# A change to a kernel

A Trainium2 kernel in raw Bass. Each change is traced through the code before it is run; then its result is given, and at the end why.

## The inputs

From the reference program:

~~~python
kernel_name = 'mk_xattn_ffn_d1_seqx_r8_d8a6bd'
~~~

The reference program's inputs, by name, type and shape:

~~~text
x: float32 [4, 512, 128]
ctx_1024: float32 [4, 154, 128]
mask_SxS2_ik0: int32 [512, 154]
L0_xattn_Wq: float32 [128, 128]
L0_xattn_bq: float32 [128]
L0_xattn_Wk: float32 [128, 128]
L0_xattn_bk: float32 [128]
L0_xattn_Wv: float32 [128, 128]
L0_xattn_bv: float32 [128]
L0_xattn_Wo: float32 [128, 128]
L0_xattn_bo: float32 [128]
L0_ffn_Wg: float32 [128, 16]
L0_ffn_W1: float32 [16, 128, 256]
L0_ffn_b1: float32 [16, 256]
L0_ffn_W11: float32 [16, 128, 256]
L0_ffn_b11: float32 [16, 256]
L0_ffn_W2: float32 [16, 256, 128]
L0_ffn_b2: float32 [16, 128]
L0_ffn_Ws1: float32 [128, 512]
L0_ffn_bs1: float32 [512]
L0_ffn_Ws11: float32 [128, 512]
L0_ffn_bs11: float32 [512]
L0_ffn_Ws2: float32 [512, 128]
L0_ffn_bs2: float32 [128]
~~~

## The kernel

This version passes the check below. Parts that the changes do not touch are left out, as marked.

~~~python
from contextlib import ExitStack
import concourse.bass as bass
from concourse import mybir
ALU = mybir.AluOpType
ACT = mybir.ActivationFunctionType
AX = mybir.AxisListType
F32 = mybir.dt.float32
F32R = mybir.dt.float32r
BF16 = mybir.dt.bfloat16
I32 = mybir.dt.int32
U32 = mybir.dt.uint32
P = 128
B, S, D = 4, 512, 128
NH, DK = 16, 8
SK = 154
SKP = 160
SKM = SK + 2
NG, HG = 4, 4
NE, H = 16, 256
# ... lines 20 to 22 left out
TOK = B * S
EPS = 1e-5
MASKED = -float(2 ** 100)
# ... lines 26 to 30 left out
PIECES = tuple((QT * c, QT) for c in range(B - 1)) + ((NT - QT, QT // 2), (NT - QT // 2, QT // 2))
# ... lines 32 to 34 left out
C_ID = 0
C_MQ = 128
# ... lines 37 to 50 left out
C_END = C_LAST + 32
V_BQ, V_BK, V_B1, V_B11 = 0, 4, 8, 12
V_END = 16
CW = SKP + P
# ... lines 55 to 61 left out
class Chain:
    def __init__(self, eng, sem):
        self.eng, self.sem, self.base, self.i, self.per, self.k = eng, sem, 0, 0, 0, 0
    def then(self, ins):
        self.k += 1
        ins.then_inc(self.sem, 1)
        self.eng.wait_ge(self.sem, self.i * self.per + (self.base + self.k))
# ... lines 69 to 73 left out
def reach(eng, sem, i, per, k):
    if isinstance(i, int) and i * per + k <= 0:
        return
    eng.wait_ge(sem, i * per + k)
# ... lines 78 to 83 left out
def build(nc, x, ctx_t, wq, wk, wv, wo, mask_q, mask_k, bias_cols, bv_rows, bo_rows, bs_rows, wg,
          w_shared, w_up, w_down, consts, out):
    stack = ExitStack()
    with stack:
        def sb(name, shape, dt=F32):
            return stack.enter_context(nc.sbuf_tensor(name, shape, dt))
        def sem(name):
            return stack.enter_context(nc.semaphore(name))
# ... lines 92 to 94 left out
        cst = sb("cst", [P, C_END])
        vec = sb("vec", [P, V_END])
        xs = sb("xs", [P, NT, D])
        x_hi, x_lo = sb("x_hi", [P, TOK], F32R), sb("x_lo", [P, TOK], F32R)
# ... lines 99 to 113 left out
        on_t = sb("on_t", [P, S])
# ... lines 115 to 129 left out
        wo_s, bvr, ctx_s = sa("wo_s", [P, D]), sa("bvr", [P, D]), sa("ctx_s", [P, B, CW])
        identb = sa("identb", [P, P], BF16)
        mq_b, mk_b = sa("mq_b", [P, QT, SKM], BF16), sa("mk_b", [P, S], BF16)
        wq_hi, wq_lo = sa("wq_hi", [P, NG * P], F32R), sa("wq_lo", [P, NG * P], F32R)
        wk_hi, wk_lo = sa("wk_hi", [P, NG * P], F32R), sa("wk_lo", [P, NG * P], F32R)
        wv_hi, wv_lo = sa("wv_hi", [P, D], F32R), sa("wv_lo", [P, D], F32R)
        mbq, mbk = sa("mbq", [P, NG]), sa("mbk", [P, NG])
        mpad = sa("mpad", [P, 2, QT, P])
        vx, vl = sa("vx", [P, NH, 32]), sa("vl", [P, NG, HG, 32])
        c_hi, c_lo = sa("c_hi", [P, CW], F32R), sa("c_lo", [P, CW], F32R)
        k_part, k_stack = sa("k_part", [P, 2, SKP], F32R), sa("k_stack", [P, 2, SKP])
        ks, ksl = sa("ks", [P, NH, SKP], F32R), sa("ksl", [P, NG, HG, 32], F32R)
        v_all = sa("v_all", [P, 2, D])
        q_part, qs = sa("q_part", [P, 2, S], F32R), sa("qs", [P, NG, S], F32R)
# ... lines 144 to 146 left out
        wq_raw, wk_raw, wv_raw = ss("wq_raw", [P, NG * P]), ss("wk_raw", [P, NG * P]), ss("wv_raw", [P, D])
        mq_raw, mk_raw = ss("mq_raw", [P, QT, SK], I32), ss("mk_raw", [P, S], I32)
        setup.close()
        pf = sa("pf", [P, RP, S])
        o_s = sa("o_s", [P, S])
        rinv = sa("rinv", [P, QT, HG])
# ... lines 153 to 156 left out
        wu = sb("wu", [P, RW, WU])
        x_t = sb("x_t", [P, 2, 4 * P])
        gate, dest = sb("gate", [P, TILES]), sb("dest", [P, TILES], U32)
        e_s, e_h = sb("e_s", [P, 2, H]), sb("e_h", [P, RH, H])
        yo = sb("yo", [P, 4, D])
        xo = sb("xo", [P, NT, 2, D])
        f_s, f_h = sb("f_s", [P, 2, S]), sb("f_h", [P, RF, S])
# ... lines 164 to 169 stand in the diff
         k_part_done, k_stack_done, ks_done, ksl_done, v_mm, v_done, rinv_done, vx_done, vl_done, q_mm,
         q_part_done, qs_done, smax_mm, max_done, mt_mm, qmax_done, st_mm, exp_done, pv_mm, os_done, ot_mm,
# ... lines 172 to 178 stand in the diff
            "k_stack_done ks_done ksl_done v_mm v_done rinv_done vx_done vl_done q_mm q_part_done qs_done smax_mm "
# ... lines 180 to 186 stand in the diff
        ld_r = [sem(f"ld_r{i}") for i in range(len(PIECES))]
        returned = [sem(f"returned{r}") for r in range(4)]
        ident = cst[:, C_ID:C_ID + P]
        def up_weights(n):
            e = block_of(n)
            return wr[:, e, :] if e < NE else wu[:, rung(n) % RW, :]
        block = stack.enter_context(nc.Block())
        @block.sync
        def _(sp):
            sp.dma_start(xs[:, 0:QT, :], x[:, 0:QT, :]).then_inc(ld_x, 16)
            sp.dma_start(cst[:, :], consts).then_inc(ld_c, 16)
            sp.dma_start(wk_raw[:, :], wk).then_inc(ld_wk, 16)
            sp.dma_start(wq_raw[:, :], wq).then_inc(ld_wq, 16)
            sp.dma_start(vec[:, :], bias_cols).then_inc(ld_c, 16)
            sp.dma_start(ctx_s[:, 0:1, :], ctx_t[:, 0:1, :]).then_inc(ld_ctx, 16)
            sp.dma_start(mq_raw[:, :, :], mask_q).then_inc(ld_m, 16)
            sp.dma_start(mk_raw[:, :], mask_k).then_inc(ld_m, 16)
            for dst, src in ((wv_raw, wv), (bvr, bv_rows), (wg_s, wg)):
                sp.dma_start(dst[:, :], src).then_inc(ld_w, 16)
            sp.dma_start(xs[:, QT:NT, :], x[:, QT:NT, :]).then_inc(ld_xr, 16)
            sp.dma_start(ctx_s[:, 1:B, :], ctx_t[:, 1:B, :]).then_inc(ld_cr, 16)
            for dst, src in ((bor, bo_rows), (wo_s, wo)):
                sp.dma_start(dst[:, :], src).then_inc(ld_wr, 16)
# ... lines 210 to 212 left out
            sp.dma_start(wd[:, :, :], w_down.rearrange("e p n -> p e n")).then_inc(ld_d, 16)
            sp.dma_start(wr[:, :, :], w_up.rearrange("e p n -> p e n")).then_inc(ld_d, 16)
            sp.wait_ge(pool_cleared, 1)
# ... lines 216 to 224 left out
            def load_weights(d):
                n = block_of(ring[d])
                e = sp.value_load(te[0:1, n:n + 1], min_val=0, max_val=NE - 1)
                if d >= RW:
                    sp.wait_ge(yo_done, ring[d - RW] + 1)
                sp.dma_start(wu[:, d % RW, :], w_dram[bass.ds(e, 1), :, :].rearrange("a p n -> (a p) n")
                             ).then_inc(ld_u[d % RW], 16)
            sp.wait_ge(biased, 16)
            sp.dma_start(w_dram.rearrange("e p n -> p e n"), wr[:, :, :]).then_inc(w_kept, 16)
            sp.wait_ge(w_kept, 16)
# ... lines 235 to 248 left out
            def load_results(i):
                t, count = PIECES[i]
                sp.dma_start(xo[:, t:t + count, :, :], pairs[:, t:t + count, :, :]).then_inc(ld_r[i], 16)
# ... lines 252 to 259 left out
            for i, (t, count) in enumerate(PIECES):
                sp.wait_ge(out_done, i + 1)
                sp.dma_start(out[:, t:t + count, :], xs[:, t:t + count, :]).then_inc(stored, 16)
            sp.wait_ge(zeroed, 16)
            sp.wait_ge(stored, 16 * len(PIECES))
        @block.vector
        def _(dve):
# ... lines 267 to 278 left out
            def scales(cols):
                dve.wait_ge(ln_std, 2)
                dve.scalar_tensor_tensor(out=nmr[:, cols], in0=mv[:, cols, 0], scalar=-1.0, in1=rstd[:, cols],
                                         op0=ALU.mult, op1=ALU.mult).then_inc(scaled, 1)
# ... lines 283 to 305 left out
            def batch_low(b, nb):
                reach(dve, turned_hi, b, 1, nb + 1)
                tok = bass.ds((b + nb) * S, S)
                dve.tensor_tensor(x_lo[:, tok], ps[:, T_, :], x_hi[:, tok].bitcast(F32), ALU.subtract).then_inc(turned_lo, 1)
# ... lines 310 to 313 left out
            def read_logits(b):
# ... lines 315 to 318 left out
                dve.tensor_tensor(lg[:, tiles, :], parts[:, :, 1, :], lg[:, tiles, :], ALU.add).then_inc(lg_done, 1)
            def pick(b, step):
                tiles = range(QT * b, QT * b + QT)
                cols = slice(QT * b, QT * b + QT)
# ... lines 323 to 332 left out
                elif step == 2:
                    ids = cst[:, C_TILE:C_TILE + NE].unsqueeze(1).to_broadcast([P, QT, NE])
                    for k, one in enumerate((one1, one2)):
                        last = dve.tensor_tensor(one[:, cols, :], choice[:, :, k:k + 1].to_broadcast([P, QT, NE]), ids,
                                                 ALU.is_equal)
                    link(last)
                else:
                    dve.tensor_tensor(sel[:, cols, :], one1[:, cols, :], one2[:, cols, :], ALU.add).then_inc(sel_done, 1)
                    dve.tensor_tensor(m2[:, cols].unsqueeze(2), top[:, :, 1:2], top[:, :, 0:1], ALU.subtract).then_inc(ex_in, 1)
            def gates(b):
                dve.wait_ge(ex_done, b + 1)
                tiles = slice(QT * b, QT * b + QT)
                for k, side in enumerate((-0.5, 0.5)):
                    dve.tensor_scalar(xr[k][:, tiles, D:D + 1], four(ex, b).unsqueeze(2), side, 0.5, ALU.mult, ALU.add)
            def per_row(v):
                return v.unsqueeze(1).to_broadcast([P, QT, NE])
            def slots(b, step):
                tiles = slice(QT * b, QT * b + QT)
                if step == 0:
                    dve.wait_ge(routing_set, 6)
                    dve.wait_ge(rank_mm, b + 1)
                    link(dve.tensor_tensor(cum[:, b + 1, :], ps[:, M_, QT * NE:QT * NE + NE], cum[:, b, :], ALU.add))
                    dve.tensor_tensor(rank[:, :, :], ps[:, M_, 0:QT * NE].rearrange("p (t e) -> p t e", e=NE),
                                      per_row(cum[:, b, :]), ALU.add).then_inc(rank_read, 1)
                elif step == 1:
                    link(dve.tensor_scalar(full_up[:, :], cum[:, b + 1, :], 1.0, float(P - 1), ALU.max, ALU.add))
                    link(dve.tensor_scalar(full_up[:, :], full_up[:, :], 7, None, ALU.logical_shift_right))
                    link(dve.tensor_copy(nb[:, b + 1, :], full_up[:, :]))
                elif step == 2:
                    link(dve.tensor_tensor(delta[:, b, :], nb[:, b + 1, :], nb[:, b, :], ALU.subtract))
                    dve.tensor_tensor_scan(end[:, b, :], delta[:, b, :], zero[:, 0:NE],
                                           end[:, b - 1, NE - 1:NE] if b else float(NE), ALU.add, ALU.add).then_inc(scanned, 1)
# ... lines 365 to 367 left out
                    link(dve.tensor_tensor(q_new[:, b, :], end[:, b, :], nb[:, b + 1, :], ALU.subtract))
                elif step == 3:
                    link(dve.tensor_tensor(q_jump[:, b, :], q_new[:, b, :], q_last[:, b, :], ALU.subtract))
                    link(dve.tensor_tensor(piece[:, :, :], piece[:, :, :], per_row(q_jump[:, b, :]), ALU.mult))
                    link(dve.tensor_tensor(piece[:, :, :], piece[:, :, :], per_row(q_last[:, b, :]), ALU.add))
                    link(dve.scalar_tensor_tensor(out=rank[:, :, :], in0=piece[:, :, :], scalar=float(P),
                                                  in1=rank[:, :, :], op0=ALU.mult, op1=ALU.add))
                else:
                    for k, one in enumerate((one1, one2)):
                        link(dve.tensor_tensor(scr2[:, tiles, :], one[:, tiles, :], rank[:, :, :], ALU.mult))
                        link(dve.tensor_reduce(slot_f[:, k, tiles], scr2[:, tiles, :], AX.X, ALU.add))
                    dve.tensor_copy(slot[:, :, tiles], slot_f[:, :, tiles]).then_inc(slots_done, 1)
            def next_blocks(b):
                dve.tensor_scalar(thr[:, b + 1, :], nb[:, b + 1, :], float(P), None, ALU.mult)
                link(dve.scalar_tensor_tensor(out=q_step[:, :], in0=delta[:, b, :], scalar=0.0, in1=q_jump[:, b, :],
                                              op0=ALU.is_gt, op1=ALU.mult))
                link(dve.tensor_tensor(q_last[:, b + 1, :], q_last[:, b, :], q_step[:, :], ALU.add))
            def tile_experts():
                link(dve.tensor_scalar(past[:, :, :], end[:, :, :], cst[:, C_ROW:C_ROW + 1], None, ALU.is_le))
                link(dve.tensor_reduce(te_part[:, :], past[:, :, :], AX.X, ALU.add))
                link(dve.scalar_tensor_tensor(out=te_one[:, 0:B], in0=past[:, :, NE - 1], scalar=-float(NE), in1=te_part[:, :],
                                              op0=ALU.mult, op1=ALU.add))
                dve.tensor_reduce(te_col[:, :], te_one[:, :], AX.X, ALU.add).then_inc(te_summed, 1)
            def low_block(c):
# ... lines 392 to 423 stand in the diff
                                    (wg_hl[:, 0:NE], wg_hl[:, NE:2 * NE], wg_s[:, :])):
                    last = dve.tensor_tensor(lo, raw, hi.bitcast(F32), ALU.subtract)
                last.then_inc(wlo_done, 1)
# ... lines 427 to 433 stand in the diff
                reach(dve, q_part_done, b, 4, m + 1)
                reach(dve, st_mm, b, 20, 5 * m + 5 - 20)
# ... lines 436 to 441 stand in the diff
                    dve.tensor_reduce(mpad[:, m % 2, q, 96 + 2 * a:98 + 2 * a],
                                      ps[:, KS_ + a, 0:2 * SKM].rearrange("p (c k) -> p c k", c=2),
                                      AX.X, ALU.max, negate=True).then_inc(max_done, 1)
            def normalize(b, m):
                reach(dve, ot_mm, b, 4, m + 1)
                if m % 4 == 0:
                    reach(dve, ont_mm, b, 1, m // 4)
                o = ps[:, T_, :].rearrange("p (q j c) -> p q j c", q=QT, j=HG)
                dve.reciprocal(rinv[:, :, :], o[:, :, :, DK]).then_inc(rinv_done, 1)
                reach(dve, rinv_done, b, 4, m + 1)
                dve.tensor_tensor(on[:, :, 32 * (m % 4):32 * (m % 4) + 32].rearrange("p q (j d) -> p q j d", d=DK),
                                  o[:, :, :, 0:DK], rinv[:, :, :].unsqueeze(3).to_broadcast([P, QT, HG, DK]),
                                  ALU.mult).then_inc(on_done, 1)
            def value_rows(b, nb):
                reach(dve, v_mm, b, 1, nb + 1)
                reach(dve, vx_done, b, 4, 4 * nb)
                reach(dve, vl_done, b, 4, 4 * nb)
                dve.tensor_tensor(v_all[:, :, :], ps[:, M_, 0:2 * D].rearrange("p (a n) -> p a n", a=2),
                                  bvr[:, :].unsqueeze(1).to_broadcast([P, 2, D]), ALU.add).then_inc(v_done, 1)
            def add_attention(b, nb):
                reach(dve, x1_mm, b, 1, nb + 1)
                if b + nb == 0:
                    dve.wait_ge(bo_added, 16)
                tiles = bass.ds((b + nb) * QT, QT)
                dve.tensor_tensor(xs[:, tiles, :], ps[:, T_, :].rearrange("p (q d) -> p q d", q=QT), xs[:, tiles, :],
                                  ALU.add).then_inc(x1_done, 1)
            def batch(b):
                last = b == B - 1
                for g in range(NG):
# ... lines 471 to 473 left out
                    if b == 0 and g == 1:
                        scales(slice(QT, NT))
                    if next1:
                        row_max(b, g + 1, 1)
                    if b == 0 and g == 0:
                        dve.wait_ge(ld_xr, 16)
# ... lines 480 to 486 left out
                    if g == 3 and not last:
                        value_rows(b, 1)
# ... lines 489 to 492 left out
                    if next1:
                        row_max(b, g + 1, 2)
# ... lines 495 to 502 left out
                    if next1:
                        row_max(b, g + 1, 3)
# ... lines 505 to 515 left out
                    if next2:
                        q_stack(b, g + 2)
                    if g == 0 and b >= 2:
                        slots(b - 2, 2)
                    if g == 3 and b:
                        pick(b - 1, 3)
                    if g or b:
                        normalize(b, g - 1)
                    if next2:
                        row_max(b, g + 2, 0)
                    if g == 0 and b >= 2:
                        slots(b - 2, 3)
# ... lines 528 to 543 stand in the diff
            def linear_half(k):
                u = k % 4
                dve.wait_ge(b_mm, k + 1)
                dve.wait_ge(silu_done, k + 1)
                if k >= RF:
                    dve.wait_ge(w2_mm, 2 * ((k - RF) // 4) + 2)
                dve.scalar_tensor_tensor(out=f_h[:, k % RF, :], in0=ps[:, AB_ + 2 * (k % 2) + 1, :],
                                         scalar=vec[:, V_B11 + u:V_B11 + u + 1], in1=f_s[:, k % 2, :],
                                         op0=ALU.add, op1=ALU.mult).then_inc(h_done, 1)
            def add_shared(c):
                dve.wait_ge(w2_mm, 2 * c + 2)
                rows = xs[:, QT * c:QT * c + QT, :]
                dve.tensor_tensor(rows, ps[:, SUM_[c % 2], :].rearrange("p (q d) -> p q d", q=QT), rows,
                                  ALU.add).then_inc(x2_done, 1)
            def publish_tiles():
                dve.wait_ge(te_mm, 1)
                dve.tensor_copy(te[:, :], ps[0:1, M_, 0:TILES]).then_inc(tile_known, 1)
# ... lines 561 to 598 left out
            def meta(g):
                dve.wait_ge(ld_g[g % 2], 16 * (g // 2) + 16)
                cols = slice(4 * g, 4 * g + 4)
# ... lines 602 to 605 left out
            def hidden(n):
                dve.wait_ge(lin_mm, n + 1)
                if n >= RH:
                    dve.wait_ge(ey_mm, n - RH + 1)
                for c in range(2):
                    dve.wait_ge(esilu_done, 2 * n + c + 1)
                    cols = slice(P * c, P * c + P)
                    dve.scalar_tensor_tensor(out=e_h[:, n % RH, cols], in0=ps[:, B_ + n % 2, cols],
                                             scalar=up_weights(n)[:, 2 * H + 2 + c:2 * H + 3 + c], in1=e_s[:, n % 2, cols],
                                             op0=ALU.add, op1=ALU.mult).then_inc(eh_done, 1)
            def result(n):
                dve.wait_ge(ey_mm, n + 1)
# ... lines 618 to 620 left out
                dve.tensor_tensor(y_b[:, n % 2, :], ps[:, Y_ + n % 2, 0:D], up_weights(n)[:, WB:WB + D],
                                  ALU.add).then_inc(y_summed, 1)
                dve.wait_ge(y_summed, n + 1)
                dve.tensor_scalar(yo[:, n % 4, :], y_b[:, n % 2, :], gate[:, n:n + 1], None,
                                  ALU.mult).then_inc(yo_done, 1)
# ... lines 626 to 633 left out
            for i, (t, count) in enumerate(PIECES):
# ... lines 635 to 637 left out
                dve.tensor_tensor(rows, rows, xo[:, t:t + count, 1, :], ALU.add).then_inc(out_done, 1)
        @block.gpsimd
        def _(pool):
            def key_stacks(b, m):
                reach(pool, k_stack_done, b, 4, m + 1)
                reach(pool, st_mm, b, 20, 5 * m + 5 - 20)
                for j in range(HG):
                    pool.tensor_scalar(ks[:, HG * (m % 4) + j, :], k_stack[:, m % 2, :],
                                       cst[:, C_SELM + j:C_SELM + j + 1],
                                       cst[:, C_SELO + j:C_SELO + j + 1], ALU.mult, ALU.add).then_inc(ks_done, 1)
                reach(pool, ks_done, b, 16, 4 * m + 4)
                pool.tensor_tensor(ksl[:, m % 4, :, :], ks[:, HG * (m % 4):HG * (m % 4) + HG, P:SKP].bitcast(F32),
                                   cst[:, C_LAST:C_LAST + 32].unsqueeze(1).to_broadcast([P, HG, 32]),
                                   ALU.add).then_inc(ksl_done, 1)
            def context_low(b):
                pool.wait_ge(ctx_hi_done, b + 1)
                pool.tensor_tensor(c_lo[:, :], ctx_s[:, b, :], c_hi[:, :].bitcast(F32), ALU.subtract).then_inc(ctx_split, 1)
            def values(b, m):
                reach(pool, v_done, b, 1, m // 4 + 1)
                reach(pool, pv_mm, b, 20, 5 * m + 5 - 20)
                cols = slice(32 * (m % 4), 32 * (m % 4) + 32)
                pool.tensor_copy(vx[:, HG * (m % 4):HG * (m % 4) + HG, 0:DK],
                                 v_all[:, 0, cols].rearrange("p (h d) -> p h d", d=DK)).then_inc(vx_done, 1)
                pool.tensor_tensor(vl[:, m % 4, :, 0:DK],
                                   v_all[:, 1, cols].rearrange("p (j d) -> p j d", d=DK),
                                   cst[:, C_QUAD:C_QUAD + HG].unsqueeze(2).to_broadcast([P, HG, DK]),
                                   ALU.mult).then_inc(vl_done, 1)
            def split_weights(e):
# ... lines 666 to 668 left out
                pool.tensor_tensor(w[:, e, 1, :], w_raw[:, e, 0:2 * H], w[:, e, 0, :].bitcast(F32), ALU.subtract).then_inc(w_split, 1)
            def inverse_std(count, cols):
                pool.tensor_scalar(var[:, cols], mv[:, cols, 1], EPS, None, ALU.add).then_inc(ln_eps, 1)
                pool.wait_ge(ln_eps, count)
                pool.tensor_tensor(rstd[:, cols], var[:, cols], half[:, cols], ALU.pow).then_inc(ln_std, 1)
# ... lines 674 to 676 left out
            def send(c, pairs):
                pool.wait_ge(routing_set, 6)
# ... lines 679 to 685 left out
            def routing_constants():
                pool.tensor_copy(up_b[:, :], cst[:, C_UP:C_UP + P]).then_inc(routing_set, 1)
                pool.tensor_copy(q_last[:, 0, :], cst[:, C_TILE:C_TILE + NE]).then_inc(routing_set, 1)
                pool.tensor_copy(te_one[:, B:B + 1], cst[:, C_FIRST:C_FIRST + 1]).then_inc(routing_set, 1)
                pool.memset(one_b[:, :], 1.0).then_inc(routing_set, 1)
                for k in range(2):
                    pool.tensor_copy(xr[k][:, :, D + 1:D + 2],
                                     cst[:, C_DEST + NT * k:C_DEST + NT * k + NT].unsqueeze(2)).then_inc(routing_set, 1)
            def batch(b):
                last = b == B - 1
                for g in range(NG):
                    if b == 0 and g == 3:
                        pool.wait_ge(ld_wr, 32)
                        pool.wait_ge(xn_done, B)
                        pool.dma_start(xs[:, :, :], bor[:, :].unsqueeze(1).to_broadcast([P, NT, D]),
                                       accum_op=ALU.add).then_inc(bo_added, 16)
                    if b == 1 and g == 1:
                        pool.wait_ge(ld_b, 16)
                        pool.wait_ge(ld_d, 32)
                        pool.dma_start(wr[:, :, WB:WB + D], bsr[:, :].unsqueeze(1).to_broadcast([P, NE, D]),
                                       accum_op=ALU.add).then_inc(biased, 16)
# ... lines 707 to 712 left out
                    if g == 1 and b < B - 1:
                        context_low(b + 1)
                    if g == 1 and b:
                        batch_inverse_std(b, -1)
                    if b == 0 and g == 0:
                        pool.wait_ge(ln_var, 2)
                        inverse_std(2, slice(QT, NT))
# ... lines 720 to 723 left out
            pool.memset(zero[:, :], 0.0).then_inc(pool_cleared, 1)
            pool.memset(half[:, :], -0.5).then_inc(half_set, 1)
            pool.memset(vx[:, :, :], 0.0)
            pool.memset(vl[:, :, :, :], 0.0).then_inc(pool_cleared, 1)
            pool.wait_ge(ln_var, 1)
            pool.wait_ge(half_set, 1)
            inverse_std(1, slice(0, QT))
            pool.wait_ge(pool_cleared, 2)
# ... lines 732 to 738 stand in the diff
            values(0, 0)
            split_weights(0)
            split_weights(1)
            for b in range(B):
                batch(b)
            batch_inverse_std(B - 1, 0)
            send(B - 2, range(2 * QT))
            send(B - 1, range(2 * QT))
            for n in range(RUN):
                pool.wait_ge(yo_done, n + 1)
# ... lines 749 to 752 left out
        def _(act):
            def batch_high(b, nb):
                reach(act, turned_mm, b, 1, nb + 1)
                act.activation(x_hi[:, bass.ds((b + nb) * S, S)], ps[:, T_, :], ACT.Copy).then_inc(turned_hi, 1)
            def copy_rows(b, nb):
                for k in range(2):
                    last = act.activation(xr[k][:, bass.ds((b + nb) * QT, QT), 0:D], xn_b[:, :, :], ACT.Copy)
                last.then_inc(copied, 1)
            def gate_exp(b):
                act.wait_ge(ex_in, b + 1)
                act.activation(ex[:, QT * b:QT * b + QT], m2[:, QT * b:QT * b + QT], ACT.Tanh, scale=0.5).then_inc(ex_done, 1)
            def norm_rows(c):
                act.wait_ge(scaled, 1)
                act.wait_ge(xt_done, c)
                for q in range(QT):
                    t = QT * c + q
                    last = act.activation(xn_b[:, q, :], xs[:, t, :], ACT.Identity, bias=nmr[:, t:t + 1],
                                          scale=rstd[:, t:t + 1])
                last.then_inc(xn_done, 1)
            def high_block(c):
                act.wait_ge(xt_done, c + 1)
                act.activation(x_hi[:, c * S:(c + 1) * S], ps[:, T_, :], ACT.Copy).then_inc(xhi_done, 1)
            act.wait_ge(pool_cleared, 1)
            act.activation(table_in[:, :], zero[:, 0:1], ACT.Exp)
            act.wait_ge(ld_wk, 16)
            act.activation(wk_hi[:, :], wk_raw[:, :], ACT.Copy).then_inc(whi_done, 1)
            act.wait_ge(ld_wq, 16)
            act.activation(wq_hi[:, :], wq_raw[:, :], ACT.Copy).then_inc(whi_done, 1)
            act.wait_ge(ld_ctx, 16)
# ... lines 782 to 788 stand in the diff
                reach(act, qs_done, b, 4, m - 1)
                act.activation(q_part[:, m % 2, :], ps[:, Q_, :], ACT.Identity, bias=mbq[:, m % 4:m % 4 + 1],
                               scale=cst[:, C_MQ:C_MQ + 1]).then_inc(q_part_done, 1)
            def q_max_rows(b, m):
                reach(act, mt_mm, b, 4, m + 1)
                act.activation(qs[96:128, m % 4, :], ps[96:128, M_, :], ACT.Copy).then_inc(qmax_done, 1)
            def exponent(b, g, t):
# ... lines 796 to 798 left out
                act.activation(pf[:, n % RP, :], ps[:, ST_ + n % 2, :], ACT.Exp, scale=DK ** -0.5).then_inc(exp_done, 1)
            def context_high(b, nb):
                reach(act, k_mm, b, 4, 4 * nb)
                reach(act, v_mm, b, 1, nb)
                act.activation(c_hi[:, :], ctx_s[:, bass.ds(b + nb, 1), :].rearrange("p a n -> p (a n)"),
                               ACT.Copy).then_inc(ctx_hi_done, 1)
            def outputs(b, g):
                reach(act, pv_mm, b, 20, 5 * g + 5)
                reach(act, ot_mm, b, 4, g)
                act.activation(o_s[:, :], ps[:, O_, :], ACT.Copy).then_inc(os_done, 1)
            def turned_outputs(b, nb):
                reach(act, ont_mm, b, 1, nb + 1)
                reach(act, x1_mm, b, 1, nb)
                act.activation(on_t[:, :], ps[:, T_, :], ACT.Copy).then_inc(ont_done, 1)
            def batch(b):
                last = b == B - 1
                for g in range(NG):
# ... lines 816 to 820 left out
                    if next2:
                        k_hi(b, g + 2)
# ... lines 823 to 829 left out
                    if g == 1 and not last:
                        if b == 0:
                            act.wait_ge(ld_cr, 16)
                        context_high(b, 1)
                    if b == 0 and g:
                        high_block(g)
# ... lines 836 to 838 left out
                    if next2:
                        q_hi(b, g + 2)
                    if next1:
                        q_max_rows(b, g + 1)
                    exponent(b, g, 4)
                    if b == 0 and g in (1, 2):
                        norm_rows(g + 1)
                    if g == 3 and last:
# ... lines 847 to 860 stand in the diff
            for b in range(B):
                batch(b)
            def silu(k):
                u = k % 4
                act.wait_ge(a_mm, k + 1)
                reach(act, h_done, 0, 0, k - 1)
                act.activation(f_s[:, k % 2, :], ps[:, AB_ + 2 * (k % 2), :], ACT.Silu,
                               bias=vec[:, V_B1 + u:V_B1 + u + 1]).then_inc(silu_done, 1)
# ... lines 869 to 883 left out
            def x_group(g):
                act.wait_ge(tx_mm, g + 1)
                if g >= 2:
                    act.wait_ge(lin_mm, 4 * (g - 1))
                act.activation(x_t[:, g % 2, :], ps[:, TX_ + g % 2, :], ACT.Copy).then_inc(xgt_done, 1)
            def silu_tile(n):
                act.wait_ge(gate_mm, n + 1)
                for c in range(2):
                    if n >= 2:
                        act.wait_ge(eh_done, 2 * (n - 2) + c + 1)
                    cols = slice(P * c, P * c + P)
                    act.activation(e_s[:, n % 2, cols], ps[:, A_ + n % 2, cols], ACT.Silu,
                                   bias=up_weights(n)[:, 2 * H + c:2 * H + c + 1]).then_inc(esilu_done, 1)
# ... lines 897 to 902 left out
        def _(pe):
            def split_mm(out_ap, w_hi_ap, w_lo_ap, m_hi_ap, m_lo_ap, start=True, stop=True):
                pe.matmul(out_ap, w_hi_ap, m_hi_ap, start=start, stop=False)
                pe.matmul(out_ap, w_hi_ap, m_lo_ap, start=False, stop=False)
                return pe.matmul(out_ap, w_lo_ap, m_hi_ap, start=False, stop=stop)
            def turn_block(c):
                pe.wait_ge(xn_done, c + 1)
                if c >= 2:
                    pe.wait_ge(on_done, c - 1)
                for q in range(QT):
                    last = pe.transpose(ps[:, T_, P * q:P * q + P], xn_b[:, q, :], ident)
                last.then_inc(xt_done, 1)
            def keep_clock(count):
# ... lines 916 to 928 stand in the diff
                    pe.wait_ge(xlo_done, m // 4 + 1)
                tok = bass.ds(b * S + m // 4 * S, S)
                w = slice(P * (m % 4), P * (m % 4) + P)
                split_mm(ps[:, Q_, :], wq_hi[:, w], wq_lo[:, w], x_hi[:, tok], x_lo[:, tok]).then_inc(q_mm, 1)
            def values(b, nb):
                reach(pe, qmax_done, b, 4, 4 * nb)
                reach(pe, lg_done, b, 1, nb - 1)
                for a, w in enumerate((slice(0, P), slice(SKP, SKP + P))):
# ... lines 937 to 945 stand in the diff
                    pe.matmul(o, identb[:, :], mq_b[:, q:q + 1, :].to_broadcast([P, 2, SKM]), start=True, stop=False)
                    pe.matmul(o, qs[0:96, m % 4, P * q:P * q + P], ks[0:96, h:h + 2, 0:SKM],
                              start=False, stop=True).then_inc(smax_mm, 1)
            def turn_max(b, m):
                reach(pe, max_done, b, 32, 8 * m + 8)
                reach(pe, qmax_done, b, 4, m)
                reach(pe, v_done, b, 1, m // 4 + 1)
# ... lines 953 to 956 left out
                for q in range(QT):
                    last = pe.transpose(ps[:, M_, P * q:P * q + P], mpad[:, m % 2, q, :], ident)
                last.then_inc(mt_mm, 1)
            def scores(b, m, t):
# ... lines 961 to 967 left out
                else:
                    pe.matmul(o, identb[:, :], mk_b[:, :], start=True, stop=False)
                    lhs = ks[:, HG * g + t - 1, 0:P]
                pe.matmul(o, lhs, qs[:, g, :], start=t == 0, stop=True).then_inc(st_mm, 1)
            def weighted(b, m, t):
                n, g = 5 * m + t, m % 4
                reach(pe, exp_done, b, 20, 5 * m + (1, 5, 5, 5, 5)[t])
                if t == 0:
# ... lines 976 to 978 left out
                    last = pe.matmul(ps[:, O_, :], vl[:, g, :, :], pf[:, n % RP, :], start=True, stop=False,
                                     skip_group_check=True)
                else:
                    j = t - 1
                    last = pe.matmul(ps[32 * j:32 * j + 32, O_, :], vx[:, HG * g + j, :], pf[:, n % RP, :],
                                     start=False, stop=True, skip_group_check=True)
                last.then_inc(pv_mm, 1)
            def turn_out(b, m):
# ... lines 987 to 992 left out
                if b == 0 and 0 <= m < QT - 1:
                    pe.wait_ge(xlo_done, m + 2)
                for q in range(QT):
                    last = pe.transpose(ps[:, T_, P * q:P * q + P], o_s[:, P * q:P * q + P], ident)
# ... lines 997 to 1015 left out
            def rank_rows(b):
                pe.wait_ge(routing_set, 6)
# ... lines 1018 to 1030 left out
            def turn_batch(b, nb):
                reach(pe, on_done, b, 4, 4 * nb + 4)
                for q in range(QT):
                    last = pe.transpose(ps[:, T_, P * q:P * q + P], on[:, q, :], ident)
# ... lines 1035 to 1041 left out
            def batch(b):
                last = b == B - 1
                for g in range(NG):
# ... lines 1045 to 1048 left out
                    if next1:
                        score_rows(b, g + 1, 1)
# ... lines 1051 to 1059 left out
                    if next1:
                        score_rows(b, g + 1, 2)
# ... lines 1062 to 1068 left out
                    if next1:
                        score_rows(b, g + 1, 3)
                    if next2:
                        queries(b, g + 2)
# ... lines 1073 to 1078 left out
                        turn_out(b, g - 1)
                    if next1:
                        scores(b, g + 1, 0)
                        scores(b, g + 1, 1)
                    for t in range(1, 5):
                        weighted(b, g, t)
                    if next2:
# ... lines 1086 to 1109 stand in the diff
                batch(b)
            def first(k):
                reach(pe, silu_done, 0, 0, k - 1)
                reach(pe, h_done, 0, 0, k - 1)
                e, u, tok = k % 4 // 2, k % 2, slice(k // 4 * S, k // 4 * S + S)
                for m, done in ((0, a_mm), (1, b_mm)):
                    cols = slice(H * m + P * u, H * m + P * u + P)
                    split_mm(ps[:, AB_ + 2 * (k % 2) + m, :], w[:, e, 0, cols], w[:, e, 1, cols], x_hi[:, tok],
                             x_lo[:, tok]).then_inc(done, 1)
# ... lines 1119 to 1128 left out
            def tile_row():
                pe.wait_ge(te_summed, 1)
                pe.matmul(ps[:, M_, 0:TILES], te_col[:, :].to_broadcast([P, P]), ident[:, 0:TILES], start=True,
# ... lines 1132 to 1172 left out
            def up(n):
# ... lines 1174 to 1179 left out
                if n >= 2:
                    pe.wait_ge(esilu_done, 2 * (n - 1))
# ... lines 1182 to 1184 left out
                last.then_inc(gate_mm, 1)
                if n >= 2:
                    pe.wait_ge(eh_done, 2 * (n - 1))
# ... lines 1188 to 1190 left out
                last.then_inc(lin_mm, 1)
            def down(n, e):
                pe.wait_ge(eh_done, 2 * n + 2)
                if n >= 2:
                    pe.wait_ge(yo_done, n - 1)
# ... lines 1196 to 1200 left out
                last.then_inc(ey_mm, 1)
# ... lines 1202 to 1206 left out
            pe.wait_ge(ld_d, 32)
# ... lines 1208 to 1243 left out
def kernel(x, ctx_1024, mask_SxS2_ik0, L0_xattn_Wq, L0_xattn_bq, L0_xattn_Wk, L0_xattn_bk, L0_xattn_Wv, L0_xattn_bv,
# ... lines 1245 to 1253 left out
    def halves(w):
# ... lines 1255 to 1294 left out
~~~

## The check

Each version is built for the chip and then run in the instruction-level simulator with its race detector on. The run must end, and the outputs must be finite and agree with the reference within bounds. A version can fail by a data race, a semaphore race, a deadlock, NaN or inf, wrong values, a read of memory that it has not written, or a refusal by the build. The simulator fills memory that was never written with NaN and refuses most reads of bytes that still belong to an earlier tile. The race detector takes semaphore waits and drains, with what follows from them, as order. Queue order serves between TensorE's matmuls and transposes, except in the row-tile case below; on another engine it does not order a compute instruction's write after an earlier compute instruction's read, whatever the distance. It also counts as data races, when nothing orders them, two engines on one PSUM bank and 32-partition quadrant, reads included; two matmuls from different row tiles of one tiling mode into one bank and quadrant; and two Pool instructions in which different Q7 cores both read or both write the same 16 partitions, the cores being counted from each operand's start partition. A wait on an engine's compute instruction covers its earlier compute instructions. Most reads of SBUF or PSUM bytes last written under another tensor's name are refused, padding included.

## Change 1, to the kernel above

~~~diff
--- before.py
+++ after.py
@@ -164,6 +164,8 @@
         ps = stack.enter_context(nc.psum_tensor("ps", [P, 8, 512], F32))
         Q_, M_, KS_, ST_, O_, T_ = 0, 1, 2, 4, 6, 7
         AB_, SUM_ = 2, (0, 6)
+        def key_bank(b, m):
+            return M_ if b == 0 and m == 0 else Q_
         TX_, A_, B_, Y_ = 0, 2, 4, 6
         (ld_x, ld_c, ld_w, ld_m, ld_ctx, ld_b, zeroed, dve_step, cleared, scanned, consts_done, whi_done, ln_var, ln_std, ln_step, normed, turned_mm, turned_hi, turned_lo, lgt_mm,
          xn_done, xt_done, xhi_done, xlo_done, ctx_hi_done, ctx_split, k_mm,
@@ -172,7 +174,7 @@
          on_done, ont_mm, ont_done, x1_mm, x1_done, w_split, lg_done, ex_in, ex_done, copied, sel_done,
          rank_mm, rank_read, slots_done, sent, tile_known, te_summed, te_mm, a_mm, b_mm, silu_done, h_done, w2_mm,
          x2_done, tx_mm, xgt_done, meta_done, gate_mm, lin_mm, esilu_done, eh_done,
-         ey_mm, yo_done, out_done, stored, ld_wk, ld_wq, ld_xr, ld_cr, ld_wr, pool_cleared, bias_done, wlo_done, scaled, routing_set, wk_split, biased, w_kept, y_summed, ld_d, ln_eps, half_set, bo_added) = (sem(n) for n in (
+         ey_mm, yo_done, out_done, stored, ld_wk, ld_wq, ld_xr, ld_cr, ld_wr, pool_cleared, bias_done, wlo_done, scaled, routing_set, wk_split, biased, w_kept, y_summed, ld_d, ln_eps, half_set, bo_added, q_half, qs_half, mpad_done) = (sem(n) for n in (
             "ld_x ld_c ld_w ld_m ld_ctx ld_b zeroed dve_step cleared scanned "
             "consts_done whi_done ln_var ln_std ln_step normed turned_mm turned_hi turned_lo lgt_mm "
             "xn_done xt_done xhi_done xlo_done ctx_hi_done ctx_split k_mm k_part_done "
@@ -180,7 +182,7 @@
             "max_done mt_mm qmax_done st_mm exp_done pv_mm os_done ot_mm on_done ont_mm ont_done x1_mm x1_done "
             "w_split lg_done ex_in ex_done copied sel_done rank_mm rank_read slots_done sent tile_known te_summed te_mm a_mm b_mm "
             "silu_done h_done w2_mm x2_done tx_mm xgt_done meta_done "
-            "gate_mm lin_mm esilu_done eh_done ey_mm yo_done out_done stored ld_wk ld_wq ld_xr ld_cr ld_wr pool_cleared bias_done wlo_done scaled routing_set wk_split biased w_kept y_summed ld_d ln_eps half_set bo_added").split())
+            "gate_mm lin_mm esilu_done eh_done ey_mm yo_done out_done stored ld_wk ld_wq ld_xr ld_cr ld_wr pool_cleared bias_done wlo_done scaled routing_set wk_split biased w_kept y_summed ld_d ln_eps half_set bo_added q_half qs_half mpad_done").split())
         ld_f = [sem(f"ld_f{par}") for par in range(2)]
         ld_g = [sem(f"ld_g{par}") for par in range(2)]
         ld_u = [sem(f"ld_u{r}") for r in range(RW)]
@@ -392,32 +394,35 @@
                 dve.wait_ge(xhi_done, c + 1)
                 dve.tensor_tensor(x_lo[:, c * S:(c + 1) * S], ps[:, T_, :],
                                   x_hi[:, c * S:(c + 1) * S].bitcast(F32), ALU.subtract).then_inc(xlo_done, 1)
-            dve.memset(mpad[:, :, :, :], 0.0)
+            low = 96 + HG
+            dve.memset(mpad[:, :, :, 0:low], 0.0)
+            for i in range(2):
+                dve.memset(mpad[:, i, :, low + SK - P:low + SK - P + 1], MASKED)
+            dve.memset(mpad[:, :, :, low + SK - P + 1:P], 0.0)
             for v, first in ((cum, 0), (nb, 1), (thr, P)):
                 dve.memset(v[:, 0, :], float(first))
+            dve.memset(mq_b[:, :, SK:SKM], MASKED / 2)
+            def low_weights(count, hi, lo, raw):
+                dve.wait_ge(whi_done, count)
+                dve.tensor_tensor(lo[:, :], raw[:, :], hi[:, :].bitcast(F32), ALU.subtract).then_inc(wk_split, 1)
             dve.wait_ge(ld_x, 16)
             block_statistics(0).then_inc(ln_var, 1)
+            low_weights(1, wk_hi, wk_lo, wk_raw)
             norm_block(0)
-            for count, (hi, lo, raw) in enumerate(((wk_hi, wk_lo, wk_raw), (wq_hi, wq_lo, wq_raw))):
-                dve.wait_ge(whi_done, count + 1)
-                dve.tensor_tensor(lo[:, :], raw[:, :], hi[:, :].bitcast(F32), ALU.subtract).then_inc(wk_split, 1)
+            low_weights(2, wq_hi, wq_lo, wq_raw)
+            dve.wait_ge(ctx_hi_done, 1)
+            dve.tensor_tensor(c_lo[:, :], ctx_s[:, 0, :], c_hi[:, :].bitcast(F32), ALU.subtract).then_inc(ctx_split, 1)
             dve.wait_ge(ld_c, 32)
             dve.tensor_scalar(mbk[:, :], vec[:, V_BK:V_BK + NG], cst[:, C_MK:C_MK + 1], None, ALU.mult)
             dve.tensor_scalar(mbq[:, :], vec[:, V_BQ:V_BQ + NG], cst[:, C_MQ:C_MQ + 1], None,
                               ALU.mult).then_inc(bias_done, 1)
-            dve.tensor_copy(identb[:, :], ident)
             low_block(0)
-            def masks():
+            def row_mask():
+                dve.tensor_copy(identb[:, :], ident)
                 dve.wait_ge(ld_m, 32)
-                dve.memset(mq_b[:, :, SK:SKM], MASKED / 2)
-                for dst, src in ((mq_b[:, :, 0:SK], mq_raw[:, :, :]), (mk_b[:, :], mk_raw[:, :])):
-                    last = dve.tensor_scalar(dst, src, 0.0, MASKED, ALU.is_equal, ALU.mult)
-                last.then_inc(consts_done, 1)
-                low = 96 + HG
-                for i in range(2):
-                    dve.memset(mpad[:, i, :, low + SK - P:low + SK - P + 1], MASKED)
-                    dve.tensor_scalar(mpad[:, i, :, low:low + SK - P], mq_raw[:, :, P:SK], 0.0, MASKED, ALU.is_equal,
-                                      ALU.mult)
+                dve.tensor_scalar(mq_b[:, :, 0:SK], mq_raw[:, :, :], 0.0, MASKED, ALU.is_equal, ALU.mult).then_inc(consts_done, 1)
+            def column_mask():
+                dve.tensor_scalar(mk_b[:, :], mk_raw[:, :], 0.0, MASKED, ALU.is_equal, ALU.mult).then_inc(consts_done, 1)
             def other_lows():
                 dve.wait_ge(whi_done, 4)
                 for hi, lo, raw in ((wv_hi[:, :], wv_lo[:, :], wv_raw[:, :]),
@@ -427,7 +432,7 @@
             def key_stack(b, m):
                 reach(dve, k_part_done, b, 4, m + 1)
                 reach(dve, ks_done, b, 16, 4 * m - 4)
-                dve.scalar_tensor_tensor(out=k_stack[:, m % 2, :], in0=ps[:, Q_, 0:SKP],
+                dve.scalar_tensor_tensor(out=k_stack[:, m % 2, :], in0=ps[:, key_bank(b, m), 0:SKP],
                                          scalar=vec[:, V_BK + m % 4:V_BK + m % 4 + 1], in1=k_part[:, m % 2, :].bitcast(F32),
                                          op0=ALU.add, op1=ALU.subtract).then_inc(k_stack_done, 1)
             def q_stack(b, m):
@@ -436,6 +441,16 @@
                 dve.scalar_tensor_tensor(out=qs[:, m % 4, :], in0=ps[:, Q_, :],
                                          scalar=vec[:, V_BQ + m % 4:V_BQ + m % 4 + 1], in1=q_part[:, m % 2, :].bitcast(F32),
                                          op0=ALU.add, op1=ALU.subtract).then_inc(qs_done, 1)
+            def first_queries():
+                for i in range(2):
+                    cols = slice(S // 2 * i, S // 2 * i + S // 2)
+                    if i:
+                        dve.wait_ge(q_part_done, 1)
+                    else:
+                        dve.wait_ge(q_half, 1)
+                    last = dve.scalar_tensor_tensor(out=qs[:, 0, cols], in0=ps[:, Q_, cols], scalar=vec[:, V_BQ:V_BQ + 1],
+                                                    in1=q_part[:, 0, cols].bitcast(F32), op0=ALU.add, op1=ALU.subtract)
+                    last.then_inc((qs_half, qs_done)[i], 1)
             def row_max(b, m, q):
                 for a in range(2):
                     reach(dve, smax_mm, b, 32, 8 * m + 2 * q + a + 1)
@@ -528,16 +543,17 @@
                     if g == 1 and b:
                         batch_norm(b, -1)
             key_stack(0, 0)
-            masks()
+            row_mask()
+            first_queries()
             other_lows()
-            q_stack(0, 0)
             row_max(0, 0, 0)
             key_stack(0, 1)
             row_max(0, 0, 1)
+            value_rows(0, 0)
             row_max(0, 0, 2)
+            row_max(0, 0, 3)
+            column_mask()
             q_stack(0, 1)
-            row_max(0, 0, 3)
-            value_rows(0, 0)
             row_max(0, 1, 0)
             for b in range(B):
                 batch(b)
@@ -732,7 +748,6 @@
             pool.wait_ge(ld_c, 32)
             pool.memset(vx[:, :, DK:DK + 1], 1.0)
             pool.tensor_copy(vl[:, :, :, DK:DK + 1], cst[:, C_QUAD:C_QUAD + HG].unsqueeze(1).unsqueeze(3).to_broadcast([P, NG, HG, 1])).then_inc(cleared, 1)
-            context_low(0)
             key_stacks(0, 0)
             key_stacks(0, 1)
             pool.wait_ge(cleared, 1)
@@ -782,7 +797,7 @@
             def k_hi(b, m):
                 reach(act, k_mm, b, 4, m + 1)
                 reach(act, k_stack_done, b, 4, m - 1)
-                act.activation(k_part[:, m % 2, :], ps[:, Q_, 0:SKP], ACT.Identity, bias=mbk[:, m % 4:m % 4 + 1],
+                act.activation(k_part[:, m % 2, :], ps[:, key_bank(b, m), 0:SKP], ACT.Identity, bias=mbk[:, m % 4:m % 4 + 1],
                                scale=cst[:, C_MK:C_MK + 1]).then_inc(k_part_done, 1)
             def q_hi(b, m):
                 reach(act, q_mm, b, 4, m + 1)
@@ -847,14 +862,26 @@
                         gate_exp(b - 1)
                     if g == 2 and b:
                         copy_rows(b, -1)
+            def first_queries():
+                act.wait_ge(q_mm, 1)
+                for i in range(2):
+                    cols = slice(S // 2 * i, S // 2 * i + S // 2)
+                    act.activation(q_part[:, 0, cols], ps[:, Q_, cols], ACT.Identity, bias=mbq[:, 0:1],
+                                   scale=cst[:, C_MQ:C_MQ + 1]).then_inc((q_half, q_part_done)[i], 1)
+            def mask_rows():
+                act.wait_ge(consts_done, 1)
+                low = 96 + HG
+                for i in range(2):
+                    act.activation(mpad[:, i, :, low:low + SK - P], mq_b[:, :, P:SK], ACT.Copy).then_inc(mpad_done, 1)
             context_high(0, 0)
+            high_block(0)
+            act.wait_ge(bias_done, 1)
+            k_hi(0, 0)
             act.wait_ge(ld_w, 48)
             for hi, raw in ((wv_hi[:, :], wv_raw), (wg_hl[:, 0:NE], wg_s)):
                 act.activation(hi, raw[:, :], ACT.Copy).then_inc(whi_done, 1)
-            high_block(0)
-            act.wait_ge(bias_done, 1)
-            k_hi(0, 0)
-            q_hi(0, 0)
+            first_queries()
+            mask_rows()
             k_hi(0, 1)
             q_hi(0, 1)
             q_max_rows(0, 0)
@@ -916,13 +943,13 @@
                 for i in range(count):
                     pe.matmul(ps[:, ST_, 0:P], zero[:, 0:P], zero[:, P:2 * P], start=True, stop=True)
             pe.wait_ge(pool_cleared, 1)
-            keep_clock(14)
+            keep_clock(22)
             pe.wait_ge(ld_c, 32)
             def keys(b, m):
                 reach(pe, ctx_split, b, 1, m // 4 + 1)
                 reach(pe, qs_done, b, 4, m)
                 w = slice(P * (m % 4), P * (m % 4) + P)
-                split_mm(ps[:, Q_, 0:SKP], wk_hi[:, w], wk_lo[:, w], c_hi[:, 0:SKP], c_lo[:, 0:SKP]).then_inc(k_mm, 1)
+                split_mm(ps[:, key_bank(b, m), 0:SKP], wk_hi[:, w], wk_lo[:, w], c_hi[:, 0:SKP], c_lo[:, 0:SKP]).then_inc(k_mm, 1)
             def queries(b, m):
                 reach(pe, k_stack_done, b, 4, m + 1)
                 if b == 0 and m >= NG:
@@ -937,9 +964,10 @@
                     last = split_mm(ps[:, M_, D * a:D * a + D], c_hi[:, w], c_lo[:, w], wv_hi[:, :], wv_lo[:, :])
                 last.then_inc(v_mm, 1)
             def score_rows(b, m, q):
-                reach(pe, qs_done, b, 4, m + 1)
-                reach(pe, ks_done, b, 16, 4 * m + 4)
+                if b or m or q >= 2:
+                    reach(pe, qs_done, b, 4, m + 1)
                 for a in range(2):
+                    reach(pe, ks_done, b, 16, 4 * m + 2 * a + 2)
                     reach(pe, max_done, b, 32, 8 * m + 2 * q + a - 1)
                     o = ps[:, KS_ + a, 0:2 * SKM].rearrange("p (c k) -> p c k", c=2)
                     h = HG * (m % 4) + 2 * a
@@ -1086,24 +1114,33 @@
                         score_rows(b, g + 2, 0)
                     if g == 2 and b:
                         logits(b, -1)
+            def first_queries():
+                pe.wait_ge(xhi_done, 1)
+                pe.wait_ge(wk_split, 2)
+                w = slice(0, P)
+                pe.matmul(ps[:, Q_, :], wq_hi[:, w], x_hi[:, 0:S], start=True, stop=False)
+                pe.matmul(ps[:, Q_, :], wq_lo[:, w], x_hi[:, 0:S], start=False, stop=False)
+                pe.wait_ge(xlo_done, 1)
+                pe.matmul(ps[:, Q_, :], wq_hi[:, w], x_lo[:, 0:S], start=False, stop=True).then_inc(q_mm, 1)
             turn_block(0)
             pe.wait_ge(wk_split, 1)
             keys(0, 0)
-            keep_clock(3)
-            pe.wait_ge(xlo_done, 1)
-            queries(0, 0)
-            keep_clock(6)
+            first_queries()
+            keep_clock(4)
             pe.wait_ge(consts_done, 1)
+            pe.wait_ge(qs_half, 1)
             score_rows(0, 0, 0)
             keys(0, 1)
             score_rows(0, 0, 1)
-            queries(0, 1)
-            score_rows(0, 0, 2)
             pe.wait_ge(wlo_done, 1)
             values(0, 0)
+            score_rows(0, 0, 2)
+            queries(0, 1)
             score_rows(0, 0, 3)
+            pe.wait_ge(mpad_done, 2)
             turn_max(0, 0)
             scores(0, 0, 0)
+            pe.wait_ge(consts_done, 2)
             scores(0, 0, 1)
             score_rows(0, 1, 0)
             for b in range(B):
~~~

### Trace

1. Hunks in order.
- `key_bank`: keys of (0,0) go to bank `M_`=1, all others to `Q_`=0.
- New semaphores `q_half`, `qs_half`, `mpad_done`.
- DVE prologue: `mpad` memsets split into columns 0:100, 126 and 127; `mq_b` memset moved early; `low_weights` split; `c_lo` for batch 0 moved to DVE; `masks` replaced by `row_mask` and `column_mask`, each incrementing `consts_done`.
- `key_stack` reads `key_bank`.
- DVE `first_queries`: two half-width reads of bank `Q_`, writing `qs`, incrementing `qs_half` and `qs_done`.
- DVE call order changed.
- Pool: `context_low(0)` removed.
- `k_hi` reads `key_bank`.
- ACT `first_queries` (`q_half`, `q_part_done`) and `mask_rows` (`mpad` columns 100:126, `mpad_done`); order changed.
- PE: `keep_clock(22)`; `keys` writes `key_bank`.
- `score_rows`: `qs_done` wait skipped for (0,0,q<2); `ks_done` wait per `a`.
- PE `first_queries`, new waits, new order.

2. Names. Three names are added at the end of both the tuple and the string, in the same order. The growth is small.

3. `mpad` ranges. `low` = 100 and `SK - P` = 26. The memsets cover 0:100, 126:127 and 127:128; ACT covers 100:126. The ranges are disjoint and together cover the row. `row_max` writes columns 96:98 and 98:100 after waiting on `smax_mm`. That follows PE's `consts_done` 1, incremented by a DVE instruction later than the memsets, so the writes are ordered. `turn_max(0,0)` follows `pe.wait_ge(mpad_done, 2)`, and PE's later turns inherit it.

4. `mq_b`. The memset of 154:156 precedes `row_mask`'s increment. ACT reads `mq_b[:, :, P:SK]` after `act.wait_ge(consts_done, 1)`. MASKED = -2^100 is exact in bf16, so the copy reproduces the old values. `consts_done` has a single producer engine, so the values 1 and 2 are unambiguous.

5. `c_lo` on DVE. `dve.wait_ge(ctx_hi_done, 1)` follows ACT's `ld_ctx` wait and the `c_hi` write. `ctx_split` now gets increment 1 from DVE and later ones from Pool. Can Pool's increment meet `keys(0,0)`'s wait for 1? `context_low(1)` waits for `ctx_hi_done` 2, which ACT raises after `reach(act, k_mm, b, 4, 4)`, and that follows `keys(0,0)`. The waits stay unambiguous.

6. Bank `M_` for keys (0,0). PE writes it and raises `k_mm` 1. `k_hi(0,0)` reads after `k_mm` 1, and `key_stack(0,0)` reads after `k_part_done` 1. The next writer is `values(0,0)`. Its own waits compute to 0 and -1 and are skipped. Before it, `score_rows(0,0,0)` waits on `ks_done` 2, and Pool raises that after `k_stack_done` 1. Both reads of `M_` therefore precede the overwrite.

7. Bank `Q_`, the PE write. `first_queries` waits on `xhi_done` 1, `wk_split` 2 and `xlo_done` 1, then raises `q_mm` 1. It is the first use of bank 0. The first matmul has `start=True` and the others accumulate over the full 512 columns.

8. Bank `Q_`, the two readers, run by hand.
- ACT: `act.wait_ge(q_mm, 1)`. For i=0 it reads `ps[:, Q_, 0:256]` and raises `q_half` to 1. For i=1 it reads `ps[:, Q_, 256:512]` and raises `q_part_done` to 1. No wait stands between the two.
- DVE: for i=0, `dve.wait_ge(q_half, 1)`, then it reads `ps[:, Q_, 0:256]` and raises `qs_half`. For i=1, `dve.wait_ge(q_part_done, 1)`, then it reads 256:512.

Is DVE's i=0 read ordered with ACT's i=1 read? `q_half` covers ACT's i=0 instruction and earlier ones, not the later one. DVE's earlier waits in the printed prologue concern ACT instructions before `first_queries`: `k_part_done` 1, `xhi_done` 1, `ctx_hi_done` 1 and `whi_done` 2. In the other direction, ACT's i=1 instruction waits on nothing from DVE after `bias_done`; `qs_half` is awaited only by PE.

`ps` is [P, 8, 512] fp32, so index `Q_` is one 2 KiB bank, and both reads span all 128 partitions, all four quadrants. The Trainium skill, "PSUM — Partial Sum Buffer", states that two engines on one bank and quadrant collide, a ScalarE read against a VectorE read included, even at disjoint columns. The check counts this pairing as a data race. The two reads are unordered on every schedule.

9. Bank `Q_`, the next write. `keys(0,1)` writes `ps[:, Q_, 0:SKP]` after `reach(pe, qs_done, 0, 4, 1)`, raised by DVE's i=1 read, which followed `q_part_done` 1. `queries(0,1)` waits on `k_stack_done` 2. Both writes follow all readers.

10. `score_rows` with the skipped wait. For q=0 and q=1 it reads `qs[0:96, 0, 0:128]` and `128:256`, inside the half covered by `pe.wait_ge(qs_half, 1)`. For q=2 it waits on `qs_done` 1. For a=0, heads 0 and 1 need `ks_done` 2; for a=1, heads 2 and 3 need 4. Pool increments once per head j, so the counts match.

11. Cycles in the new order.
- ACT: `high_block(0)` needs `xt_done` 1, which needs `xn_done` from `norm_block(0)`, whose body is left out. DVE's `low_weights(1)` needs only `whi_done` 1.
- PE: `values(0,0)` waits on `wlo_done` from `other_lows`, which needs `whi_done` 4; ACT raises that before its `first_queries`.
- DVE: `value_rows(0,0)` needs `v_mm` 1, issued after `score_rows(0,0,1)`, whose `max_done` waits of 1 and 2 come from `row_max(0,0,0)`.
- `score_rows(0,0,2)` needs `max_done` 3 and 4 from `row_max(0,0,1)`, which precedes `value_rows`.
- `score_rows(0,0,3)` needs 5 and 6 from `row_max(0,0,2)`.
- `key_stack(0,1)` needs `k_hi(0,1)`, which follows `mask_rows` and `k_mm` 2, both reachable.

No cycle appears in the printed lines.

12. `mk_b`. `column_mask` follows `row_mask`'s `ld_m` wait on DVE, and `scores(0,0,1)` follows `consts_done` 2. The t=0 branch of `scores` is left out. The overlay of `pf` on the setup area holding `mk_raw` is also partly left out, so the later read of `mk_raw` cannot be settled here.

13. Weighing. The fault of step 8 is certain: DVE's read of `ps[:, Q_, 0:256]` and ACT's read of `ps[:, Q_, 256:512]` share bank 0 on all quadrants with no semaphore between them. It arises in the prologue, ahead of the open point in step 12. The version is expected to fail with a PSUM bank conflict reported as a data race.

Verdict before the run: it fails with a data race (chance of passing: 4 in 100).

### Result

The version failed with a data race.

~~~text
PsumBankConflict: PSUM bank conflict (core 0): DVE READ(ps) and the earlier Activation READ(ps) both use PSUM bank 0, partitions 0-31, and nothing orders them: the earlier instruction is Activation instruction #10 and engine DVE is only synchronized with Activation instructions through #9.
Prior Instruction I-2708 : ACT Activation out=[dt.float32r@q_part_set+256:[[1024, 128], [1, 256]]] in=[dt.float32@ps_set+256:[[4096, 128], [1, 256]], dt.float32@mbq_set:[[4, 128], [1, 1]], dt.float32@cst_set+128:[[465, 128], [1, 1]], 0] func=ActivationFunctionType.Identity  update:S[q_part_done]++1
Current Instruction I-635 : DVE TensorScalarPtr wait:S[q_half]>=1 out=[dt.float32r@qs_set:[[2048, 128], [1, 256]]] in=[dt.float32@ps_set:[[4096, 128], [1, 256]], dt.float32@vec_set:[[16, 128], [1, 1]], dt.float32@q_part_set:[[1024, 128], [1, 256]]] op0=AluOpType.add reverse0=False op1=AluOpType.subtract reverse1=False apply_transpose=False is_tensor_scalar_addr=False is_scalar_tensor_tensor=True is_tensor_tensor_scan=False negate_second_output=False  update:S[qs_half]++1
~~~

## Trying a fix

Step 8 found it: I-635, DVE's `q_half` read of bank 0, and I-2708, Activation #10 at offset 256, are unordered, DVE knowing Activation only through #9. ACT must await `qs_half` before its second half; delaying DVE's first read instead would lose the early handover.

~~~diff
--- before.py
+++ after.py
@@ -867,4 +867,6 @@
                 for i in range(2):
                     cols = slice(S // 2 * i, S // 2 * i + S // 2)
+                    if i:
+                        act.wait_ge(qs_half, 1)
                     act.activation(q_part[:, 0, cols], ps[:, Q_, cols], ACT.Identity, bias=mbq[:, 0:1],
                                    scale=cst[:, C_MQ:C_MQ + 1]).then_inc((q_half, q_part_done)[i], 1)
~~~

The four reads of bank 0 now form one chain: ACT, `q_half`, DVE, `qs_half`, ACT, `q_part_done`, DVE. The new wait closes no cycle, since DVE's first half needs only `k_part_done` 1, the mask loads and `q_half`, all raised without ACT's second half. The remaining risk is a second fault hidden so far, such as the late read of `mk_raw` against the overlaid `pf`; the wait for `consts_done` 2 likely covers it. Chance of passing: 84 in 100.

The patched version passed the check.

The run confirms the exchange `q_half`, `qs_half`, `q_part_done` in the simulator; the patched version was not run on a chip. The patch cures the fault and gives up the overlap of ACT's second half with DVE's first. The forecast's "needs only `k_part_done` 1, the mask loads and `q_half`" is too narrow: earlier DVE code also waits for `ctx_hi_done` 1, `xhi_done` 1 and others, all raised before ACT's second half. Its `pf` remark guessed at left-out lines, and PE's wait for `consts_done` 2 stands only after `scores(0, 0, 0)`, so it does not order what follows that call's `st_mm` alone.

## Why change 1 failed

The Trainium skill, "PSUM — Partial Sum Buffer", decides the case: two engines on one bank and quadrant collide, read against read and at disjoint columns included. Before the change `q_stack` read the bank only after `reach(dve, q_part_done, b, 4, m + 1)`, behind ACT's single read.

On a chip. The result would suffer when the reads overlap: the same page reports status 1004 and mostly wrong data for colliding readers; not run on hardware.

The trace in hindsight. Step 8 decided it. Its remark that ACT's i=1 instruction waits on nothing from DVE after `bias_done` holds for direct waits only: `q_mm` stands behind PE's `xlo_done` wait, which DVE's `low_block(0)` raises after `bias_done`. That still precedes DVE's `first_queries`, so the conclusion stands.

Step 11 left the body of `norm_block` open. Step 12 left open the late read of `mk_raw`; the patched version keeps `column_mask` unchanged and passed, so the check accepts it, as it does the `M_` ordering of step 6 and the split `ctx_split` producers of step 5.

To carry over. When a PSUM evacuation is split into column halves so that a second engine can start early, check that every access of the first engine to that bank and quadrant is ordered with every access of the second, in either direction: the second waits for it, or it waits for the second, as in the patch. Disjoint columns of one bank do not separate two engines, readers included.
